# A change to a kernel

A Trainium2 kernel in raw Bass. Each change is traced through the code before it is run; then its result is given, and at the end why.

## The inputs

From the reference program:

~~~python
kernel_name = 'mk_flamingo_gated_d1_seqx_r4_0e168e'
~~~

The reference program's inputs, by name, type and shape:

~~~text
x: float32 [4, 1024, 256]
ctx_1024: float32 [4, 77, 256]
mask_BxS2_if1: int32 [4, 77]
g_xattn: float32 [1]
g_ffn: float32 [1]
L0_xattn_Wq: float32 [256, 256]
L0_xattn_Wk: float32 [256, 256]
L0_xattn_Wv: float32 [256, 256]
L0_xattn_Wo: float32 [256, 256]
L0_ffn_Wr: float32 [48, 256]
L0_ffn_W1: float32 [48, 4, 256, 256]
L0_ffn_b1: float32 [48, 4, 256]
L0_ffn_W2: float32 [48, 4, 256, 64]
L0_ffn_b2: float32 [48, 4, 64]
~~~

## The kernel

This version passes the check below. Parts that the changes do not touch are left out, as marked.

~~~python
from contextlib import ExitStack
import concourse.bass as bass
from concourse import mybir
F32 = mybir.dt.float32
BF16 = mybir.dt.bfloat16
I32 = mybir.dt.int32
U32 = mybir.dt.uint32
ALU = mybir.AluOpType
ACT = mybir.ActivationFunctionType
AX = mybir.AxisListType
one = bass.ds
P = 128
B, N, D = 4, 1024, 256
NK = 77
H, DK = 16, 16
DV = DK + 1
E, S, M, KO = 48, 4, 256, 64
KC = D // P
TOK = B * N
NT = TOK // P
CAP = int(1.5 * TOK / E)
EPS = 1e-5
HH = H // KC
FLAT = HH * NK
ROWS = 32
RG = P // ROWS
HR = ROWS // DK
WIDE = KC * HR * NK
PV_AT, LG_AT = WIDE, 512 - P
CH = 124
NCH = -(-FLAT // CH)
CHUNKS = (0, 1, 4, 2, 3)
HALF = N // 2
G2 = 64
LP = G2 + E
LT = 4
GT = LT // 2
NG = NT // LT
NL = 2 * NG
GB = NG // B
SORT = CAP.bit_length() - 1
ROUNDS = CAP // 8
RS = ROUNDS // LT
STEPS = NG * LT
W = 12
KEPT = 8
OVER_X = 3
WLOADS = 16 * (S + 1)
XG = 8
NM = S * 2
MASKED = 1e30
TAKEN = -3e38
GROUPS = ((0, 4), (4, 8), (8, 10))
TLAG, SLAG, DLAG, OLAG, GLAG = 1, 2, 3, 4, 5
SETS = NT // 8
PICK = GLAG + LT
META = 9
AHEAD = 6
LEAD = 3
ORDERING = list(enumerate((level, stage, part) for level in range(3) for stage in range(SORT + 1)
                          for part in range(2 if stage or level == 1 else 1)))
V_CTX = 1 + KC
V_KEPT = V_CTX + 9
V_VALUES = V_KEPT + 1 + B
V_KEPT_CTX = V_VALUES + KC
V_KEYS = V_KEPT_CTX + 1 + HR
V_BLOCKS = V_KEYS + NCH
V_PARAMS = V_BLOCKS + 3
C_IDENT, C_SHIFTED, C_EARLIER, C_HEADS, C_ALL = 2, 4, 6, 9, 14
C_READY = C_ALL + 11
C_MERGE = C_READY + 5
A_GATE = 1
A_KEYS = A_GATE + HR
MERGE_LIM, MERGE_SUM, MERGE_PLACE = 21, 39, 58
def chunk(i):
    a = CH * i
    n = min(CH, FLAT - a)
    return a, n, a // NK, (a + n - 1) // NK - a // NK + 1
def paced(e, piece):
    free = NM * (e - W) + 2 * min(piece, S - 1) + 2
    return max(free, NM + (NM * (E - W + 8) * ((S + 1) * (e - W) + piece)) // ((S + 1) * (E - W)))
def there(k, lag):
    return not isinstance(k, int) or 0 <= k - lag < NT
def past(t, back):
    return not isinstance(t, int) or t >= back
def apart(eng, s, value):
    value = value if isinstance(value, int) else eng.to_reg(value)
    eng.wait_ge(s["ready"], 1)
    return value
def compare(dve, a, b, n, w, part):
    av, bv = (t[:, 0:n * CAP].rearrange("p (m t w) -> p m t w", t=2, w=w) for t in (a, b))
    return dve.tensor_tensor(bv[:, :, part, :], av[:, :, 0, :], av[:, :, 1, :], (ALU.max, ALU.min)[part])
def build(nc, x, ctx_in, mask, g_xattn, g_ffn, Wq, Wk, Wv, Wo, Wr, W1, b1, W2, b2, out):
    normed = nc.dram_tensor("normed", [TOK, D], F32, kind="Internal").ap()
    table = nc.dram_tensor("table", [E * NL * CAP, 2], F32, kind="Internal").ap()
    out_rows = out.rearrange("b n d -> (b n) d")
    with ExitStack() as ctx:
        def sb(name, shape, dt=F32):
            return ctx.enter_context(nc.sbuf_tensor(name, shape, dt))
        score_ps = ctx.enter_context(nc.psum_tensor("score_ps", [P, 4, 512], F32))
        bank = [ctx.enter_context(nc.psum_tensor(f"bank{i}", [P, 512], F32)) for i in range(4)]
        names = """ready ctx_in wk_in wv_in wts_in mask_in small_in consts v_prep a_prep p_prep
            stat1 aggr1 var1 rstd1 xn_ready xT_ps xT_sb q_ps q_sb s_ps top_done p_exp pt_ps pt_sb pv_ps den_done
            o_ready s_out p_sub oT_ps oT_sb y_ps x1_ready stat2 aggr2 var2 rstd2 x2_ready x2T_ps x2T_sb lg_ps lg_sb
            loaded eight places taken filed out_stored premerge ids_done merge exp_done turn table_stored slots_ready
            xg_ps xg_sb h_ps h_act y2_ps yT_sb back_ps yo_ready scattered""".split()
        s = {n: ctx.enter_context(nc.semaphore(n)) for n in names}
        x_in = [ctx.enter_context(nc.semaphore(f"x_in{i}")) for i in range(2 * B)]
        x2_stored = [ctx.enter_context(nc.semaphore(f"x2_stored{i}")) for i in range(2)]
        w_in = [ctx.enter_context(nc.semaphore(f"w_in{i}")) for i in range(W)]
        meta_in = [ctx.enter_context(nc.semaphore(f"meta_in{i}")) for i in range(W)]
        xg_in = [ctx.enter_context(nc.semaphore(f"xg_in{i}")) for i in range(XG)]
        xall = sb("xall", [P, NT, D])
        proj = sb("proj", [P, 4 * KC * D + B * KC * NCH * 3 * DV])
        wq, wk, wv, wo = (proj[:, i * KC * D:(i + 1) * KC * D].rearrange("p (k n) -> p k n", k=KC) for i in range(4))
# ... lines 116 to 145 left out
        after = B * D + KC * B * NK
# ... lines 147 to 151 left out
        x2 = sb("x2", [P, 2, D])
# ... lines 153 to 166 left out
        m8 = sb("m8", [LP, 2, RS, 8])
        i8 = sb("i8", [LP, 2, RS, 8], U32)
        lval = sb("lval", [LP, NG, CAP])
        lidx = sb("lidx", [LP, NG, CAP], BF16)
        logit_by_group = logit[:].rearrange("p (h c) -> p h c", h=GB)
        lval_by_step, lidx_by_step = (a[:].rearrange("p g (s w) -> p (g s) w", s=LT) for a in (lval, lidx))
        w1 = [sb(f"w1_{i}", [P, S, KC, M])[:] for i in range(KEPT)]
        w2 = [sb(f"w2_{i}", [P, S, 2, KO])[:] for i in range(KEPT)]
        W1S, W2S = S * KC * M, S * 2 * KO
# ... lines 176 to 183 left out
        slot_of = sb("slot_of", [P, E], U32)
        meta = sb("meta", [P, E, 2])
        hT = probT[:, :, 0:NM, :]
        xg = [xn[:, 0, :], xn[:, 1, :]] + [t[:, a].rearrange("p c t -> p (c t)") for t in (qT, oT, x2T) for a in range(2)]
        xgT, yo = xT, x2
        yT = o_sb[:].rearrange("p a (c t) -> p a c t", c=S // 2)
        listbase_i = sb("listbase_i", [LP, NG], I32)
        listbase = sb("listbase", [LP, NG])
        late = probT[0:LP].rearrange("p a q t -> p (a q t)")
        ids_f = late[:, 0:NG * CAP].rearrange("p (l c) -> p l c", l=NG)
        slot_i, base_i, slot_f, base_f = (late[:, NG * CAP + i * CAP:NG * CAP + (i + 1) * CAP] for i in range(4))
        both = sb("both", [LP, E])
        lim = sb("lim", [LP, 2])
        wz = sb("wz", [LP, 2])
# ... lines 198 to 205 left out
        at = [0]
        def take(n):
            at[0] += n
            return free[:, at[0] - n:at[0]]
        above, at_least, vexp = (take(NG * CAP).rearrange("p (l c) -> p l c", l=NG) for _ in range(3))
        ahead_a, ahead_b = take(3 * CAP), take(3 * CAP)
        sort_a, sort_b = take(CAP), take(CAP)
        lower, expo, place = take(CAP)[0:E], take(CAP)[0:E], take(CAP)
        best = sort_a[0:E]
        tab = prob[0:LP].rearrange("p a f -> p (a f)")[:, 0:NG * CAP * 2].rearrange("p (l c w) -> p l c w", l=NG, w=2)
        xpairs = xall[:].rearrange("p (n u) d -> p n u d", u=2)
# ... lines 217 to 227 left out
        def _(sp):
# ... lines 229 to 232 left out
            def load_w1(e, *slices):
                for sl in slices or range(S):
                    sp.dma_start(w1[e % W][:, sl], W1[e][sl].rearrange("(p c) m -> p c m", c=KC)
                                 ).then_inc(w_in[e % W], 16)
            def load_w2(e):
                sp.dma_start(w2[e % W], W2[e].rearrange("s (p c) k -> p s c k", c=2)).then_inc(w_in[e % W], 16)
            def store_normed(b, j, u):
                sp.wait_ge(s["x2_ready"], 8 * b + 2 * j + u + 1)
                sp.dma_start(normed[one((8 * b + j + 4 * u) * P, P)], x2[:, u, :]).then_inc(x2_stored[u], 16)
            for dst, src, sem in ((wk, Wk, "wk_in"), (None, None, "ctx_in"), (wv, Wv, "wv_in"), (wq, Wq, "wts_in"),
                                  (wo, Wo, "wts_in")):
                if dst is None:
                    sp.dma_start(ctx_sb, ctx_in.rearrange("b k d -> k b d")).then_inc(s[sem], 16)
                else:
                    sp.dma_start(dst, src.rearrange("(k p) n -> p k n", p=P)).then_inc(s[sem], 16)
            load_x(0, 0)
            for i in range(1, 2 * B):
                load_x(i // 2, i % 2)
            for e in range(KEPT):
                load_w1(e)
                load_w2(e)
            with sp.Fori(0, B) as b:
                with sp.Fori(0, 4) as j:
                    store_normed(b, j, 0)
                    store_normed(b, j, 1)
                for u in range(2):
                    sp.dma_start(out[one(b, 1)][0][u * HALF:(u + 1) * HALF].rearrange("(j p) d -> p j d", p=P),
                                 xpairs[:, one(4 * b, 4), u, :]).then_inc(s["out_stored"], 16)
            sp.wait_ge(s["lg_ps"], NT)
            for e in range(KEPT + OVER_X, W):
                load_w1(e)
                load_w2(e)
            sp.wait_ge(s["out_stored"], 16 * 2 * B)
            for e in range(KEPT, KEPT + OVER_X):
                load_w1(e)
                load_w2(e)
            for e in range(W, E):
                for sl in range(S):
                    sp.wait_ge(s["h_act"], paced(e, sl))
                    load_w1(e, sl)
                sp.wait_ge(s["h_act"], paced(e, S))
                sp.wait_ge(s["y2_ps"], e - W + 1)
                load_w2(e)
            sp.wait_ge(s["out_stored"], 16 * 2 * B)
        @block.gpsimd
        def _(pool):
            made = [0]
            def make(ins):
                made[0] += 1
                ins.then_inc(s["consts"], 1)
                pool.wait_ge(s["consts"], made[0])
# ... lines 284 to 319 left out
            def normalise(t, u, ln, i, to, done):
                pool.tensor_scalar(to[:, u, :], xall[:, t, :], ln[1][:, i, 0:1], ln[3][:, i, 0:1], ALU.subtract,
                                   ALU.mult).then_inc(s[done], 1)
            def file(q, v):
                pool.wait_ge(s["places"], RS * q + RS)
                pool.tensor_copy(lval_by_step[:, q:q + 1, :], m8[:, v:v + 1].rearrange("p a r w -> p a (r w)")
                                 ).then_inc(s["filed"], 1)
                pool.tensor_copy(lidx_by_step[:, q:q + 1, :], i8[:, v:v + 1].rearrange("p a r w -> p a (r w)")
                                 ).then_inc(s["filed"], 1)
            def first_rstd(g):
                rstd(g, SETS * g, SETS, ln1, "aggr1", SETS * g + SETS, "var1", "rstd1")
            def subtract_top(t):
# ... lines 332 to 336 left out
            def step(k):
                if there(k, GLAG):
                    t = k - GLAG
                    rstd(2 * t, t % 2, 1, ln2, "aggr2", t + 1, "var2", "var2")
                    pool.wait_ge(s["var2"], 2 * t + 2)
                    pool.tensor_scalar(ln2[3][:, t % 2, 1:2], ln2[1][:, t % 2, 0:1], ln2[3][:, t % 2, 0:1], -1.0, ALU.mult,
                                       ALU.mult).then_inc(s["rstd2"], 1)
                if there(k, SLAG):
                    subtract_top(k - SLAG)
                if there(k, 0):
                    if k >= 2:
                        pool.wait_ge(s["xT_ps"], k - 1)
                    pool.wait_ge(s["rstd1"], k // SETS + 1)
                    normalise(k, k % 2, ln1, k, xn, "xn_ready")
                if k + 1 < NT // SETS:
                    first_rstd(k + 1)
                if past(k, PICK + 1):
                    file(k - PICK - 1, (k - PICK - 1) % 2)
            first_rstd(0)
            for k in range(NT + GLAG):
                step(k)
            q = NT + GLAG - PICK - 1
# ... lines 359 to 363 left out
            make(pool.tensor_copy(slot_f, slot_i.bitcast(I32)))
            make(pool.tensor_copy(base_f[0:E], base_i[0:E].bitcast(I32)))
            assert made[0] == C_MERGE
            for q in range(STEPS - LT, STEPS):
                file(q, q % 2)
            pool.wait_ge(s["filed"], 2 * STEPS + 4)
            pool.tensor_tensor(ids_f, lidx[:], listbase[:].rearrange("p (l a) -> p l a", a=1)
                               .broadcast_to([LP, NG, CAP]), ALU.add).then_inc(s["ids_done"], 1)
            pool.wait_ge(s["ids_done"], 1)
            pool.tensor_copy(tab[:, :, :, 0].bitcast(U32), ids_f).then_inc(s["ids_done"], 1)
            def gather_meta(e):
                pool.indirect_dma_start(meta[:, e, :], None, table,
                                        bass.IndirectOffsetOnAxis(ap=slot_of[:, e:e + 1], axis=0)
                                        ).then_inc(meta_in[e % W], 16)
            def gather_tokens(e):
                pool.wait_ge(meta_in[e % W], 16 * (e // W) + 16)
                if e >= XG:
                    pool.wait_ge(s["xg_ps"], e - XG + 1)
                pool.indirect_dma_start(xg[e % XG], None, normed,
                                        bass.IndirectOffsetOnAxis(ap=meta[:, e, 0:1].bitcast(U32), axis=0)
                                        ).then_inc(xg_in[e % XG], 16)
            def scatter(e):
                pool.wait_ge(s["yo_ready"], e + 1)
                if e:
                    pool.wait_ge(s["scattered"], 16 * e)
                pool.indirect_dma_start(out_rows, bass.IndirectOffsetOnAxis(ap=meta[:, e, 0:1].bitcast(U32), axis=0),
                                        yo[:, e % 2, :], None, compute_op=ALU.add).then_inc(s["scattered"], 16)
            pool.wait_ge(s["slots_ready"], 1)
            pool.wait_ge(s["table_stored"], 32)
            for u in range(2):
                pool.wait_ge(x2_stored[u], 16 * NT // 2)
            pool.wait_ge(s["out_stored"], 16 * 2 * B)
            for e in range(LEAD):
                gather_meta(e)
            for e in range(AHEAD):
                gather_tokens(e)
                if e + LEAD < META:
                    gather_meta(e + LEAD)
            for e in range(E):
                if e + AHEAD < E:
                    gather_tokens(e + AHEAD)
                scatter(e)
                if e + META < E:
                    gather_meta(e + META)
            pool.wait_ge(s["scattered"], 16 * E)
        @block.vector
        def _(dve):
            prep = [0]
            def link(ins, more=False):
                prep[0] += 1
                ins.then_inc(s["v_prep"], 1)
                if not more:
                    dve.wait_ge(s["v_prep"], prep[0])
# ... lines 417 to 474 left out
                dve.tensor_copy(work[:, 0:1, :], logit_by_group[:, g % GB:g % GB + 1, :]).then_inc(s["loaded"], 1)
            def most_of(q, at, rr):
                r, v = RS * at + rr, at % 2
                if r == 0:
                    dve.wait_ge(s["loaded"], apart(dve, s, q // LT + 3))
                else:
                    dve.wait_ge(s["taken"], apart(dve, s, (ROUNDS - 1) * (q // LT) + r + 1))
                if rr == 0:
                    dve.wait_ge(s["filed"], apart(dve, s, 2 * q + 2))
                dve.max(m8[:, v, rr, :], work[:, r % 3, :]).then_inc(s["eight"], 1)
            def take_out(q, at, rr):
                r, v = RS * at + rr, at % 2
                if r + 1 == ROUNDS:
                    return places_of(q, at, rr)
                if r > 1:
                    dve.wait_ge(s["places"], apart(dve, s, RS * q + rr - 1))
                dve.wait_ge(s["eight"], apart(dve, s, RS * q + rr + 1))
                dve.match_replace(work[:, (r + 1) % 3, :], m8[:, v, rr, :], work[:, r % 3, :], TAKEN
                                  ).then_inc(s["taken"], 1)
            def places_of(q, at, rr):
                if rr < 0:
                    q, at, rr = q - 1, at - 1, rr + RS
                r, v = RS * at + rr, at % 2
                if r < 0:
                    return
                dve.wait_ge(s["eight"], apart(dve, s, RS * q + rr + 1))
                dve.max_index(i8[:, v, rr, :], m8[:, v, rr, :], work[:, r % 3, :]).then_inc(s["places"], 1)
            def statistics(g):
                if g % 2 == 0:
                    for i in range(2):
                        dve.wait_ge(x_in[g + i], 16)
                for i in range(SETS):
                    if g:
                        dve.wait_ge(s["aggr1"], SETS * (g - 1) + i + 1)
                    dve.bn_stats(ln1[0][:, i, :], xall[:, SETS * g + i, :]).then_inc(s["stat1"], 1)
                for i in range(SETS):
                    dve.wait_ge(s["stat1"], SETS * g + i + 1)
                    dve.bn_aggr(ln1[1][:, SETS * g + i, :], ln1[0][:, i, :]).then_inc(s["aggr1"], 1)
# ... lines 513 to 519 left out
            def weighted(t):
                v = t % 2
                pv = pv_psum.rearrange("p c (h d) -> p c h d", d=DV)
                inverse = den[:, v, :].rearrange("p (c h a) -> p c h a", c=KC, a=1)
                dve.wait_ge(s["pv_ps"], KC * t + KC)
                dve.reciprocal(inverse, pv[:, :, :, DK:DV]).then_inc(s["den_done"], 1)
                dve.wait_ge(s["den_done"], t + 1)
                if t >= 2:
                    dve.wait_ge(s["oT_ps"], t - 1)
                dve.tensor_tensor(o_sb[:, v, :].rearrange("p (c h d) -> p c h d", c=KC, d=DK), pv[:, :, :, 0:DK],
                                  inverse.broadcast_to([P, KC, HH, DK]), ALU.mult).then_inc(s["o_ready"], 1)
            def first_sum(t):
                dve.wait_ge(s["y_ps"], t + 1)
                dve.scalar_tensor_tensor(out=xall[:, t:t + 1, :], in0=y_psum.rearrange("p (a d) -> p a d", a=1),
                                         scalar=gate[:, 0:1], in1=xall[:, t:t + 1, :], op0=ALU.mult,
                                         op1=ALU.add).then_inc(s["x1_ready"], 1)
            def second_stats(t):
                dve.wait_ge(s["x1_ready"], t + 1)
                dve.bn_stats(ln2[0][:, t % 2, :], xall[:, t:t + 1, :]).then_inc(s["stat2"], 1)
            def second_aggr(t):
                dve.wait_ge(s["stat2"], t + 1)
                dve.bn_aggr(ln2[1][:, t % 2, :], ln2[0][:, t % 2, :]).then_inc(s["aggr2"], 1)
            def step(k):
                q, at = k - PICK, (k - PICK) % LT
                picking = k >= PICK
                if there(k, SLAG):
                    tops(k - SLAG)
                if picking:
                    if at == 0:
                        load_logits(q // LT)
                    most_of(q, at, 0)
                    take_out(q, at, 0)
                    most_of(q, at, 1)
                    places_of(q, at, -1)
                    take_out(q, at, 1)
                    places_of(q, at, 0)
                    most_of(q, at, 2)
                if there(k, DLAG):
                    weighted(k - DLAG)
                if picking:
                    places_of(q, at, 1)
                    take_out(q, at, 2)
                if there(k, OLAG):
                    first_sum(k - OLAG)
                if picking:
                    most_of(q, at, 3)
                if there(k, OLAG):
                    second_stats(k - OLAG)
                if picking:
                    places_of(q, at, 2)
                if there(k, OLAG):
                    second_aggr(k - OLAG)
                if picking:
                    take_out(q, at, 3)
            def last_step(k):
                q, at = k - PICK, (k - PICK) % LT
                most_of(q, at, 0)
                places_of(q, at, -1)
                take_out(q, at, 0)
                order_some()
                if there(k, OLAG):
                    first_sum(k - OLAG)
                most_of(q, at, 1)
                if there(k, OLAG):
                    second_stats(k - OLAG)
                places_of(q, at, 0)
                if there(k, OLAG):
                    second_aggr(k - OLAG)
                take_out(q, at, 1)
                order_some()
                most_of(q, at, 2)
                places_of(q, at, 1)
                if there(k, DLAG):
                    weighted(k - DLAG)
                take_out(q, at, 2)
                order_some()
                most_of(q, at, 3)
                places_of(q, at, 2)
                order_some()
                take_out(q, at, 3)
                order_some()
            ordering = iter(ORDERING)
            def order_some():
                i, (level, stage, part) = next(ordering, (None, (None, None, None)))
                if i is None:
                    return
                if i == 0:
                    dve.wait_ge(s["filed"], 2 * (STEPS - 2 * LT) + 4)
                elif part == 0:
                    dve.wait_ge(s["premerge"], i)
                a, b = (ahead_a, ahead_b) if stage % 2 else (ahead_b, ahead_a)
                n = (3, 2, 1)[level]
                if stage:
                    ins = compare(dve, a, b, n, CAP >> stage, part)
                elif level == 0:
                    ins = dve.tensor_tensor(b[:].rearrange("p (n c) -> p n c", n=n), lval[:, 0:6:2, :],
                                            lval[:, 1:6:2, ::-1], ALU.max)
                elif part == 0:
                    ins = dve.tensor_tensor(b[:, 0:CAP], a[:, 0:CAP], a[:, CAP:2 * CAP][:, ::-1], ALU.max)
                else:
                    dve.wait_ge(s["filed"], 2 * (STEPS - LT) + 4)
                    ins = dve.tensor_tensor(b[:, CAP:2 * CAP], a[:, 2 * CAP:3 * CAP], lval[:, 6, ::-1], ALU.max)
                ins.then_inc(s["premerge"], 1)
            statistics(0)
            for k in range(NT + SLAG):
                if k == 2:
# ... lines 626 to 632 left out
            for at in range(LT):
                for rr in range(RS):
                    q = STEPS - LT + at
                    most_of(q, at, rr)
                    places_of(q, at, rr - 1)
                    take_out(q, at, rr)
                    order_some()
                    order_some()
            assert next(ordering, None) is None
            merged = [0]
            def then(ins, more=False):
                merged[0] += 1
                ins.then_inc(s["merge"], 1)
                if not more:
                    dve.wait_ge(s["merge"], merged[0])
            dve.wait_ge(s["premerge"], len(ORDERING))
            dve.wait_ge(s["filed"], 2 * STEPS + 4)
            dve.wait_ge(s["consts"], C_MERGE)
            then(dve.tensor_tensor(sort_a, ahead_b[:, 0:CAP], lval[:, NG - 1, ::-1], ALU.max))
            for stage in range(SORT):
                for part in range(2):
                    then(compare(dve, *((sort_b, sort_a) if stage % 2 else (sort_a, sort_b)), 1, CAP >> stage + 1,
# ... lines 655 to 666 left out
            def by_list(t, half):
                return t[:].rearrange("p k (b u h) -> p k b u h", b=B, u=2)[:, :, :, half, :]
            def of_half(t, half):
                return t[G2 * half:G2 * half + E].rearrange("p k (b h) -> p k b h", b=B)
# ... lines 671 to 697 left out
            sums(2, 3, cut[:, 0, :])
            for half in range(2):
                then(dve.tensor_copy(of_half(cuts, half), by_list(cut, half)), half == 0)
            for g in range(NG):
                then(dve.tensor_scalar(above[:, g, :], slot_f, cuts[:, 0, g:g + 1], cuts[:, 1, g:g + 1], ALU.is_ge,
                                       ALU.mult), g + 1 < NG)
            then(dve.tensor_reduce(place, above.rearrange("p l c -> p c l"), AX.X, ALU.add))
            then(dve.tensor_tensor(place, place, base_f, ALU.add))
            assert merged[0] == MERGE_PLACE, merged[0]
            dve.wait_ge(s["turn"], 1)
            dve.tensor_copy(slot_of[:], bank[0][:, 0:E]).then_inc(s["slots_ready"], 1)
            def turned(e):
                dve.wait_ge(s["xg_ps"], e + 1)
                dve.tensor_copy(xgT[:, e % 2, :, :], bank[2][:, D * (e % 2):D * (e % 2) + D]
                                .rearrange("p (c t) -> p c t", c=KC)).then_inc(s["xg_sb"], 1)
            def biased(e):
# ... lines 714 to 716 left out
                for c in range(S // 2):
                    dve.tensor_scalar(yT[:, e % 2, c, :], bank[3 - 2 * (e % 2)][:, c * P:(c + 1) * P],
                                      b2T[:, c, e:e + 1], None, ALU.add).then_inc(s["yT_sb"], 1)
            def weigh(e):
                dve.wait_ge(s["back_ps"], e + 1)
                if e >= 2:
                    dve.wait_ge(s["scattered"], 16 * (e - 1))
                dve.tensor_scalar(yo[:, e % 2, :], bank[0][:, 0:D], meta[:, e, 1:2], None, ALU.mult
                                  ).then_inc(s["yo_ready"], 1)
# ... lines 726 to 735 left out
        def _(act):
# ... lines 737 to 754 left out
            def step(k, u):
                def turn_out(t, v, ready, src, dst, done, scale=1.0):
                    act.wait_ge(s[ready], t + 1)
                    act.activation(dst[:, v, :, :], src.rearrange("p (c t) -> p c t", c=KC), ACT.Copy, scale=scale
                                   ).then_inc(s[done], 1)
                def probs_out(g):
                    t, v = k - DLAG, (u + DLAG) % 2
                    q0, q1 = GROUPS[g]
                    act.wait_ge(s["pt_ps"], 3 * t + g + 1)
                    act.activation(probT[0:CH, v, q0:q1, :], bank[g % 2][0:CH, 0:P * (q1 - q0)]
                                   .rearrange("p (q t) -> p q t", t=P), ACT.Copy).then_inc(s["pt_sb"], 1)
                if there(k, SLAG):
                    t, v = k - SLAG, (u + SLAG) % 2
                    act.wait_ge(s["s_ps"], t + 1)
                    if t >= 2:
                        act.wait_ge(s["pt_ps"], 3 * (t - 1))
                    act.activation(prob[:, v, :].rearrange("p (c g x) -> p g c x", c=KC, g=RG), score_out, ACT.Copy
                                   ).then_inc(s["s_out"], 1)
                if there(k, TLAG):
                    turn_out(k - TLAG, (u + TLAG) % 2, "xT_ps", xt_ps, xT, "xT_sb")
                if k >= NT + SLAG and there(k, OLAG):
                    turn_out(k - OLAG, (u + OLAG) % 2, "oT_ps", ot_ps, oT, "oT_sb")
                if there(k, DLAG):
                    probs_out(0)
                    probs_out(1)
                if there(k, GLAG):
                    t, v = k - GLAG, (u + GLAG) % 2
                    if t >= 2:
                        act.wait_ge(s["x2T_ps"], t - 1)
                        act.wait_ge(x2_stored[v], 8 * (t - v))
                    act.wait_ge(s["rstd2"], t + 1)
                    act.activation(x2[:, v, :], xall[:, t, :], ACT.Identity, bias=ln2[3][:, v, 1:2],
                                   scale=ln2[3][:, v, 0:1]).then_inc(s["x2_ready"], 1)
                if k < NT + SLAG and there(k, OLAG):
                    turn_out(k - OLAG, (u + OLAG) % 2, "oT_ps", ot_ps, oT, "oT_sb")
                if there(k, DLAG):
                    probs_out(2)
                if there(k, GLAG):
                    turn_out(k - GLAG, (u + GLAG) % 2, "x2T_ps", xt_ps, x2T, "x2T_sb")
                if there(k, TLAG):
                    turn_out(k - TLAG, (u + TLAG) % 2, "q_ps", q_psum, qT, "q_sb", -DK ** -0.5)
                if there(k, GLAG):
                    t, v = k - GLAG, (u + GLAG) % 2
                    act.wait_ge(s["lg_ps"], t + 1)
                    if t >= 8:
                        act.wait_ge(s["loaded"], t // LT + 1)
                    j = t // 2 % 4
                    act.activation(logit[G2 * v:G2 * v + E, j * P:j * P + P], lg_psum[G2 * v:G2 * v + E, :], ACT.Copy
                                   ).then_inc(s["lg_sb"], 1)
                if there(k, SLAG):
                    t, v = k - SLAG, (u + SLAG) % 2
                    act.wait_ge(s["p_sub"], t + 1)
                    act.activation(prob[:, v, :], prob[:, v, :], ACT.Exp).then_inc(s["p_exp"], 1)
            for k in range(NT + GLAG):
                step(k, k % 2)
            act.wait_ge(s["merge"], MERGE_LIM)
            act.activation(expo, best, ACT.Exp, bias=lim[0:E, 1:2], accum_out=wz[0:E, 1:2]).then_inc(s["exp_done"], 1)
            act.activation(vexp, lval[:], ACT.Exp, bias=lim[:, 1:2]).then_inc(s["exp_done"], 1)
            act.wait_ge(s["exp_done"], 2)
            act.wait_ge(s["merge"], MERGE_SUM)
            act.activation(tab[:, :, :, 1], vexp, ACT.Copy, scale=wz[:, 0:1]).then_inc(s["exp_done"], 1)
            act.wait_ge(s["ids_done"], 2)
            act.wait_ge(s["exp_done"], 3)
            rows = table.rearrange("(e b u c) w -> u e b (c w)", e=E, b=B, u=2)
            for half in range(2):
                act.dma_start(rows[half], tab[G2 * half:G2 * half + E].rearrange("p (b h) c w -> p b (h c w)", b=B)
                              ).then_inc(s["table_stored"], 16)
            act.preload_act_table(ACT.Gelu)
            for e in range(E):
# ... lines 824 to 832 left out
        def _(pe):
# ... lines 834 to 1008 left out
            for k in range(NT + GLAG):
                if k == SLAG:
                    pe.wait_ge(s["v_prep"], V_PARAMS)
                    pe.wait_ge(s["consts"], C_ALL)
                step(k, k % 8)
            pe.wait_ge(s["merge"], MERGE_PLACE)
            pe.matmul(bank[0][:, 0:E], place, both[:], start=True, stop=True).then_inc(s["turn"], 1)
            def turn_tokens(e):
                pe.wait_ge(xg_in[e % XG], 16 * (e // XG) + 16)
                if e >= 2:
                    pe.wait_ge(s["xg_sb"], e - 1)
# ... lines 1020 to 1022 left out
                mm.then_inc(s["xg_ps"], 1)
            def hidden(e, half):
                if half == 0:
                    pe.wait_ge(s["xg_sb"], e + 1)
# ... lines 1027 to 1067 left out
_INS = ["x", "ctx_1024", "mask_BxS2_if1", "g_xattn", "g_ffn", "L0_xattn_Wq", "L0_xattn_Wk", "L0_xattn_Wv",
        "L0_xattn_Wo", "L0_ffn_Wr", "L0_ffn_W1", "L0_ffn_b1", "L0_ffn_W2", "L0_ffn_b2"]
def kernel(**inputs):
# ... lines 1071 to 1076 left out
    for name in _INS:
        a = _np.ascontiguousarray(inputs[name])
        arrays[f"in_{name}_dram"] = a
        args.append(nc.dram_tensor(f"in_{name}_dram", a.shape, _mybir.dt.from_np(a.dtype), kind="ExternalInput").ap())
    args.append(nc.dram_tensor("out_0_dram", (B, N, D), F32, kind="ExternalOutput").ap())
# ... lines 1082 to 1085 left out
~~~

## The check

Each version is built for the chip and then run in the instruction-level simulator with its race detector on. The run must end, and the outputs must be finite and agree with the reference within bounds. A version can fail by a data race, a semaphore race, a deadlock, NaN or inf, wrong values, a read of memory that it has not written, or a refusal by the build. The simulator fills memory that was never written with NaN and refuses most reads of bytes that still belong to an earlier tile. The race detector takes semaphore waits and drains, with what follows from them, as order. Queue order serves between TensorE's matmuls and transposes, except in the row-tile case below; on another engine it does not order a compute instruction's write after an earlier compute instruction's read, whatever the distance. It also counts as data races, when nothing orders them, two engines on one PSUM bank and 32-partition quadrant, reads included; two matmuls from different row tiles of one tiling mode into one bank and quadrant; and two Pool instructions in which different Q7 cores both read or both write the same 16 partitions, the cores being counted from each operand's start partition. A wait on an engine's compute instruction covers its earlier compute instructions. Most reads of SBUF or PSUM bytes last written under another tensor's name are refused, padding included.

## Change 1, to the kernel above

~~~diff
--- before.py
+++ after.py
@@ -54,11 +54,11 @@
 TLAG, SLAG, DLAG, OLAG, GLAG = 1, 2, 3, 4, 5
 SETS = NT // 8
 PICK = GLAG + LT
-META = 9
-AHEAD = 6
-LEAD = 3
-ORDERING = list(enumerate((level, stage, part) for level in range(3) for stage in range(SORT + 1)
-                          for part in range(2 if stage or level == 1 else 1)))
+META = 7
+EARLY = 5
+JUMP = 6
+FIRST = 6
+FOLD = 1 + 2 * SORT
 V_CTX = 1 + KC
 V_KEPT = V_CTX + 9
 V_VALUES = V_KEPT + 1 + B
@@ -71,7 +71,7 @@
 C_MERGE = C_READY + 5
 A_GATE = 1
 A_KEYS = A_GATE + HR
-MERGE_LIM, MERGE_SUM, MERGE_PLACE = 21, 39, 58
+MERGE_LIM, MERGE_SUM, MERGE_CUTS = 21, 39, 48
 def chunk(i):
     a = CH * i
     n = min(CH, FLAT - a)
@@ -93,6 +93,7 @@
 def build(nc, x, ctx_in, mask, g_xattn, g_ffn, Wq, Wk, Wv, Wo, Wr, W1, b1, W2, b2, out):
     normed = nc.dram_tensor("normed", [TOK, D], F32, kind="Internal").ap()
     table = nc.dram_tensor("table", [E * NL * CAP, 2], F32, kind="Internal").ap()
+    idtab = nc.dram_tensor("idtab", [E * NL * CAP, 1], U32, kind="Internal").ap()
     out_rows = out.rearrange("b n d -> (b n) d")
     with ExitStack() as ctx:
         def sb(name, shape, dt=F32):
@@ -102,13 +103,14 @@
         names = """ready ctx_in wk_in wv_in wts_in mask_in small_in consts v_prep a_prep p_prep
             stat1 aggr1 var1 rstd1 xn_ready xT_ps xT_sb q_ps q_sb s_ps top_done p_exp pt_ps pt_sb pv_ps den_done
             o_ready s_out p_sub oT_ps oT_sb y_ps x1_ready stat2 aggr2 var2 rstd2 x2_ready x2T_ps x2T_sb lg_ps lg_sb
-            loaded eight places taken filed out_stored premerge ids_done merge exp_done turn table_stored slots_ready
+            loaded eight places taken filed out_stored premerge tab_ids ids_stored merge exp_done turn table_stored slots_ready
             xg_ps xg_sb h_ps h_act y2_ps yT_sb back_ps yo_ready scattered""".split()
         s = {n: ctx.enter_context(nc.semaphore(n)) for n in names}
         x_in = [ctx.enter_context(nc.semaphore(f"x_in{i}")) for i in range(2 * B)]
         x2_stored = [ctx.enter_context(nc.semaphore(f"x2_stored{i}")) for i in range(2)]
         w_in = [ctx.enter_context(nc.semaphore(f"w_in{i}")) for i in range(W)]
         meta_in = [ctx.enter_context(nc.semaphore(f"meta_in{i}")) for i in range(W)]
+        first_in = [ctx.enter_context(nc.semaphore(f"first_in{i}")) for i in range(FIRST)]
         xg_in = [ctx.enter_context(nc.semaphore(f"xg_in{i}")) for i in range(XG)]
         xall = sb("xall", [P, NT, D])
         proj = sb("proj", [P, 4 * KC * D + B * KC * NCH * 3 * DV])
@@ -167,9 +169,10 @@
         m8 = sb("m8", [LP, 2, RS, 8])
         i8 = sb("i8", [LP, 2, RS, 8], U32)
         lval = sb("lval", [LP, NG, CAP])
-        lidx = sb("lidx", [LP, NG, CAP], BF16)
+        ids = sb("ids", [LP, NG, CAP], U32)
+        first = sb("first", [P, FIRST], U32)
         logit_by_group = logit[:].rearrange("p (h c) -> p h c", h=GB)
-        lval_by_step, lidx_by_step = (a[:].rearrange("p g (s w) -> p (g s) w", s=LT) for a in (lval, lidx))
+        lval_by_step, ids_by_step = (a[:].rearrange("p g (s w) -> p (g s) w", s=LT) for a in (lval, ids))
         w1 = [sb(f"w1_{i}", [P, S, KC, M])[:] for i in range(KEPT)]
         w2 = [sb(f"w2_{i}", [P, S, 2, KO])[:] for i in range(KEPT)]
         W1S, W2S = S * KC * M, S * 2 * KO
@@ -190,8 +193,7 @@
         listbase_i = sb("listbase_i", [LP, NG], I32)
         listbase = sb("listbase", [LP, NG])
         late = probT[0:LP].rearrange("p a q t -> p (a q t)")
-        ids_f = late[:, 0:NG * CAP].rearrange("p (l c) -> p l c", l=NG)
-        slot_i, base_i, slot_f, base_f = (late[:, NG * CAP + i * CAP:NG * CAP + (i + 1) * CAP] for i in range(4))
+        slot_i, base_i, slot_f, base_f = (late[:, i * CAP:(i + 1) * CAP] for i in range(4))
         both = sb("both", [LP, E])
         lim = sb("lim", [LP, 2])
         wz = sb("wz", [LP, 2])
@@ -208,9 +210,9 @@
             at[0] += n
             return free[:, at[0] - n:at[0]]
         above, at_least, vexp = (take(NG * CAP).rearrange("p (l c) -> p l c", l=NG) for _ in range(3))
-        ahead_a, ahead_b = take(3 * CAP), take(3 * CAP)
+        folds = take(CAP), take(CAP)
         sort_a, sort_b = take(CAP), take(CAP)
-        lower, expo, place = take(CAP)[0:E], take(CAP)[0:E], take(CAP)
+        lower, expo = take(CAP)[0:E], take(CAP)[0:E]
         best = sort_a[0:E]
         tab = prob[0:LP].rearrange("p a f -> p (a f)")[:, 0:NG * CAP * 2].rearrange("p (l c w) -> p l c w", l=NG, w=2)
         xpairs = xall[:].rearrange("p (n u) d -> p n u d", u=2)
@@ -238,7 +240,7 @@
                 sp.dma_start(w2[e % W], W2[e].rearrange("s (p c) k -> p s c k", c=2)).then_inc(w_in[e % W], 16)
             def store_normed(b, j, u):
                 sp.wait_ge(s["x2_ready"], 8 * b + 2 * j + u + 1)
-                sp.dma_start(normed[one((8 * b + j + 4 * u) * P, P)], x2[:, u, :]).then_inc(x2_stored[u], 16)
+                sp.dma_start(normed[(8 * b + j + 4 * u) * P:(8 * b + j + 4 * u + 1) * P], x2[:, u, :]).then_inc(x2_stored[u], 16)
             for dst, src, sem in ((wk, Wk, "wk_in"), (None, None, "ctx_in"), (wv, Wv, "wv_in"), (wq, Wq, "wts_in"),
                                   (wo, Wo, "wts_in")):
                 if dst is None:
@@ -251,13 +253,21 @@
             for e in range(KEPT):
                 load_w1(e)
                 load_w2(e)
-            with sp.Fori(0, B) as b:
-                with sp.Fori(0, 4) as j:
+            def store_ids(g):
+                sp.wait_ge(s["filed"], 2 * LT * (g + 1) + 4)
+                rows = idtab.rearrange("(e b u h c) w -> b h u e (c w)", e=E, b=B, u=2, h=GB)[g // GB][g % GB]
+                for half in range(2):
+                    sp.dma_start(rows[half], ids[G2 * half:G2 * half + E, g, :]).then_inc(s["ids_stored"], 16)
+            for b in range(B):
+                for j in range(4):
                     store_normed(b, j, 0)
                     store_normed(b, j, 1)
+                    t = 8 * b + 2 * j
+                    if t % LT == 2 and t >= PICK + 1:
+                        store_ids((t - PICK - 1) // LT)
                 for u in range(2):
-                    sp.dma_start(out[one(b, 1)][0][u * HALF:(u + 1) * HALF].rearrange("(j p) d -> p j d", p=P),
-                                 xpairs[:, one(4 * b, 4), u, :]).then_inc(s["out_stored"], 16)
+                    sp.dma_start(out[b][u * HALF:(u + 1) * HALF].rearrange("(j p) d -> p j d", p=P),
+                                 xpairs[:, 4 * b:4 * b + 4, u, :]).then_inc(s["out_stored"], 16)
             sp.wait_ge(s["lg_ps"], NT)
             for e in range(KEPT + OVER_X, W):
                 load_w1(e)
@@ -266,6 +276,8 @@
             for e in range(KEPT, KEPT + OVER_X):
                 load_w1(e)
                 load_w2(e)
+            for g in range((NT - PICK) // LT, NG):
+                store_ids(g)
             for e in range(W, E):
                 for sl in range(S):
                     sp.wait_ge(s["h_act"], paced(e, sl))
@@ -324,8 +336,23 @@
                 pool.wait_ge(s["places"], RS * q + RS)
                 pool.tensor_copy(lval_by_step[:, q:q + 1, :], m8[:, v:v + 1].rearrange("p a r w -> p a (r w)")
                                  ).then_inc(s["filed"], 1)
-                pool.tensor_copy(lidx_by_step[:, q:q + 1, :], i8[:, v:v + 1].rearrange("p a r w -> p a (r w)")
-                                 ).then_inc(s["filed"], 1)
+                pool.tensor_scalar(ids_by_step[:, q:q + 1, :], i8[:, v:v + 1].rearrange("p a r w -> p a (r w)"),
+                                   listbase[:, q // LT:q // LT + 1], None, ALU.add).then_inc(s["filed"], 1)
+            folded = [0]
+            def fold_some(n):
+                for i in range(folded[0], min(folded[0] + n, FOLD * (NG - 2))):
+                    l, stage, part = 1 + i // FOLD, (i % FOLD + 1) // 2, (i % FOLD + 1) % 2
+                    a, b = folds[(stage + 1) % 2], folds[stage % 2]
+                    if stage == 0:
+                        pool.wait_ge(s["filed"], 2 * LT * (l + 1) + 4)
+                    if i and (stage == 0 or part == 0):
+                        pool.wait_ge(s["premerge"], i)
+                    if stage == 0:
+                        ins = pool.tensor_tensor(b, a if l > 1 else lval[:, 0, :], lval[:, l, ::-1], ALU.max)
+                    else:
+                        ins = compare(pool, a, b, 1, CAP >> stage, part)
+                    ins.then_inc(s["premerge"], 1)
+                    folded[0] += 1
             def first_rstd(g):
                 rstd(g, SETS * g, SETS, ln1, "aggr1", SETS * g + SETS, "var1", "rstd1")
             def subtract_top(t):
@@ -352,6 +379,8 @@
                     first_rstd(k + 1)
                 if past(k, PICK + 1):
                     file(k - PICK - 1, (k - PICK - 1) % 2)
+                if past(k, PICK + 2 * LT + 1):
+                    fold_some(4)
             first_rstd(0)
             for k in range(NT + GLAG):
                 step(k)
@@ -364,23 +393,33 @@
             make(pool.tensor_copy(slot_f, slot_i.bitcast(I32)))
             make(pool.tensor_copy(base_f[0:E], base_i[0:E].bitcast(I32)))
             assert made[0] == C_MERGE
-            for q in range(STEPS - LT, STEPS):
+            fold_some(FOLD * (NG - 2))
+            file(STEPS - LT, 0)
+            def table_ids(a, b):
+                pool.wait_ge(s["filed"], 2 * LT * b + 4)
+                pool.tensor_copy(tab[:, a:b, :, 0].bitcast(U32), ids[:, a:b, :]).then_inc(s["tab_ids"], 1)
+            pool.wait_ge(s["pt_ps"], len(GROUPS) * NT)
+            table_ids(0, NG - 1)
+            for q in range(STEPS - LT + 1, STEPS):
                 file(q, q % 2)
-            pool.wait_ge(s["filed"], 2 * STEPS + 4)
-            pool.tensor_tensor(ids_f, lidx[:], listbase[:].rearrange("p (l a) -> p l a", a=1)
-                               .broadcast_to([LP, NG, CAP]), ALU.add).then_inc(s["ids_done"], 1)
-            pool.wait_ge(s["ids_done"], 1)
-            pool.tensor_copy(tab[:, :, :, 0].bitcast(U32), ids_f).then_inc(s["ids_done"], 1)
+            table_ids(NG - 1, NG)
+            def gather_ids(e):
+                pool.indirect_dma_start(first[:, e:e + 1], None, idtab,
+                                        bass.IndirectOffsetOnAxis(ap=slot_of[:, e:e + 1], axis=0)
+                                        ).then_inc(first_in[e], 16)
             def gather_meta(e):
                 pool.indirect_dma_start(meta[:, e, :], None, table,
                                         bass.IndirectOffsetOnAxis(ap=slot_of[:, e:e + 1], axis=0)
                                         ).then_inc(meta_in[e % W], 16)
             def gather_tokens(e):
-                pool.wait_ge(meta_in[e % W], 16 * (e // W) + 16)
+                if e < FIRST:
+                    pool.wait_ge(first_in[e], 16)
+                else:
+                    pool.wait_ge(meta_in[e % W], 16 * (e // W) + 16)
                 if e >= XG:
                     pool.wait_ge(s["xg_ps"], e - XG + 1)
-                pool.indirect_dma_start(xg[e % XG], None, normed,
-                                        bass.IndirectOffsetOnAxis(ap=meta[:, e, 0:1].bitcast(U32), axis=0)
+                rows = first[:, e:e + 1] if e < FIRST else meta[:, e, 0:1].bitcast(U32)
+                pool.indirect_dma_start(xg[e % XG], None, normed, bass.IndirectOffsetOnAxis(ap=rows, axis=0)
                                         ).then_inc(xg_in[e % XG], 16)
             def scatter(e):
                 pool.wait_ge(s["yo_ready"], e + 1)
@@ -389,22 +428,30 @@
                 pool.indirect_dma_start(out_rows, bass.IndirectOffsetOnAxis(ap=meta[:, e, 0:1].bitcast(U32), axis=0),
                                         yo[:, e % 2, :], None, compute_op=ALU.add).then_inc(s["scattered"], 16)
             pool.wait_ge(s["slots_ready"], 1)
-            pool.wait_ge(s["table_stored"], 32)
+            pool.wait_ge(s["ids_stored"], 16 * 2 * NG)
             for u in range(2):
                 pool.wait_ge(x2_stored[u], 16 * NT // 2)
+            for e in range(3):
+                gather_ids(e)
+            for e in range(4):
+                gather_tokens(e)
+                if e + 3 < FIRST:
+                    gather_ids(e + 3)
+            pool.wait_ge(s["table_stored"], 32)
+            gather_meta(0)
+            gather_tokens(4)
+            gather_meta(1)
             pool.wait_ge(s["out_stored"], 16 * 2 * B)
-            for e in range(LEAD):
-                gather_meta(e)
-            for e in range(AHEAD):
-                gather_tokens(e)
-                if e + LEAD < META:
-                    gather_meta(e + LEAD)
             for e in range(E):
-                if e + AHEAD < E:
-                    gather_tokens(e + AHEAD)
+                for i in range(e + EARLY + (e > JUMP), min(e + EARLY + 1 + (e >= JUMP), E)):
+                    gather_tokens(i)
                 scatter(e)
-                if e + META < E:
-                    gather_meta(e + META)
+                if e == 0:
+                    gather_meta(FIRST)
+                for i in range(e + META + (e > FIRST - 2), min(e + META + 1 + (e >= FIRST - 2), E)):
+                    gather_meta(i)
+                if e + 2 < FIRST:
+                    gather_meta(e + 2)
             pool.wait_ge(s["scattered"], 16 * E)
         @block.vector
         def _(dve):
@@ -576,7 +623,6 @@
                 most_of(q, at, 0)
                 places_of(q, at, -1)
                 take_out(q, at, 0)
-                order_some()
                 if there(k, OLAG):
                     first_sum(k - OLAG)
                 most_of(q, at, 1)
@@ -586,40 +632,14 @@
                 if there(k, OLAG):
                     second_aggr(k - OLAG)
                 take_out(q, at, 1)
-                order_some()
                 most_of(q, at, 2)
                 places_of(q, at, 1)
                 if there(k, DLAG):
                     weighted(k - DLAG)
                 take_out(q, at, 2)
-                order_some()
                 most_of(q, at, 3)
                 places_of(q, at, 2)
-                order_some()
                 take_out(q, at, 3)
-                order_some()
-            ordering = iter(ORDERING)
-            def order_some():
-                i, (level, stage, part) = next(ordering, (None, (None, None, None)))
-                if i is None:
-                    return
-                if i == 0:
-                    dve.wait_ge(s["filed"], 2 * (STEPS - 2 * LT) + 4)
-                elif part == 0:
-                    dve.wait_ge(s["premerge"], i)
-                a, b = (ahead_a, ahead_b) if stage % 2 else (ahead_b, ahead_a)
-                n = (3, 2, 1)[level]
-                if stage:
-                    ins = compare(dve, a, b, n, CAP >> stage, part)
-                elif level == 0:
-                    ins = dve.tensor_tensor(b[:].rearrange("p (n c) -> p n c", n=n), lval[:, 0:6:2, :],
-                                            lval[:, 1:6:2, ::-1], ALU.max)
-                elif part == 0:
-                    ins = dve.tensor_tensor(b[:, 0:CAP], a[:, 0:CAP], a[:, CAP:2 * CAP][:, ::-1], ALU.max)
-                else:
-                    dve.wait_ge(s["filed"], 2 * (STEPS - LT) + 4)
-                    ins = dve.tensor_tensor(b[:, CAP:2 * CAP], a[:, 2 * CAP:3 * CAP], lval[:, 6, ::-1], ALU.max)
-                ins.then_inc(s["premerge"], 1)
             statistics(0)
             for k in range(NT + SLAG):
                 if k == 2:
@@ -636,19 +656,16 @@
                     most_of(q, at, rr)
                     places_of(q, at, rr - 1)
                     take_out(q, at, rr)
-                    order_some()
-                    order_some()
-            assert next(ordering, None) is None
             merged = [0]
             def then(ins, more=False):
                 merged[0] += 1
                 ins.then_inc(s["merge"], 1)
                 if not more:
                     dve.wait_ge(s["merge"], merged[0])
-            dve.wait_ge(s["premerge"], len(ORDERING))
+            dve.wait_ge(s["premerge"], FOLD * (NG - 2))
             dve.wait_ge(s["filed"], 2 * STEPS + 4)
             dve.wait_ge(s["consts"], C_MERGE)
-            then(dve.tensor_tensor(sort_a, ahead_b[:, 0:CAP], lval[:, NG - 1, ::-1], ALU.max))
+            then(dve.tensor_tensor(sort_a, folds[SORT % 2], lval[:, NG - 1, ::-1], ALU.max))
             for stage in range(SORT):
                 for part in range(2):
                     then(compare(dve, *((sort_b, sort_a) if stage % 2 else (sort_a, sort_b)), 1, CAP >> stage + 1,
@@ -698,12 +715,10 @@
             sums(2, 3, cut[:, 0, :])
             for half in range(2):
                 then(dve.tensor_copy(of_half(cuts, half), by_list(cut, half)), half == 0)
+            assert merged[0] == MERGE_CUTS, merged[0]
             for g in range(NG):
                 then(dve.tensor_scalar(above[:, g, :], slot_f, cuts[:, 0, g:g + 1], cuts[:, 1, g:g + 1], ALU.is_ge,
-                                       ALU.mult), g + 1 < NG)
-            then(dve.tensor_reduce(place, above.rearrange("p l c -> p c l"), AX.X, ALU.add))
-            then(dve.tensor_tensor(place, place, base_f, ALU.add))
-            assert merged[0] == MERGE_PLACE, merged[0]
+                                       ALU.mult), True)
             dve.wait_ge(s["turn"], 1)
             dve.tensor_copy(slot_of[:], bank[0][:, 0:E]).then_inc(s["slots_ready"], 1)
             def turned(e):
@@ -719,6 +734,8 @@
                                       b2T[:, c, e:e + 1], None, ALU.add).then_inc(s["yT_sb"], 1)
             def weigh(e):
                 dve.wait_ge(s["back_ps"], e + 1)
+                if e < FIRST:
+                    dve.wait_ge(meta_in[e], 16)
                 if e >= 2:
                     dve.wait_ge(s["scattered"], 16 * (e - 1))
                 dve.tensor_scalar(yo[:, e % 2, :], bank[0][:, 0:D], meta[:, e, 1:2], None, ALU.mult
@@ -813,7 +830,7 @@
             act.wait_ge(s["exp_done"], 2)
             act.wait_ge(s["merge"], MERGE_SUM)
             act.activation(tab[:, :, :, 1], vexp, ACT.Copy, scale=wz[:, 0:1]).then_inc(s["exp_done"], 1)
-            act.wait_ge(s["ids_done"], 2)
+            act.wait_ge(s["tab_ids"], 2)
             act.wait_ge(s["exp_done"], 3)
             rows = table.rearrange("(e b u c) w -> u e b (c w)", e=E, b=B, u=2)
             for half in range(2):
@@ -1011,8 +1028,12 @@
                     pe.wait_ge(s["v_prep"], V_PARAMS)
                     pe.wait_ge(s["consts"], C_ALL)
                 step(k, k % 8)
-            pe.wait_ge(s["merge"], MERGE_PLACE)
-            pe.matmul(bank[0][:, 0:E], place, both[:], start=True, stop=True).then_inc(s["turn"], 1)
+            pe.wait_ge(s["consts"], C_MERGE)
+            pe.matmul(bank[0][:, 0:E], base_f, both[:], start=True, stop=False)
+            for g in range(NG):
+                pe.wait_ge(s["merge"], MERGE_CUTS + g + 1)
+                mm = pe.matmul(bank[0][:, 0:E], above[:, g, :], both[:], start=False, stop=(g + 1 == NG))
+            mm.then_inc(s["turn"], 1)
             def turn_tokens(e):
                 pe.wait_ge(xg_in[e % XG], 16 * (e // XG) + 16)
                 if e >= 2:
~~~

### Trace

1. The diff, hunk by hunk.
 - Constants: META 7, EARLY, JUMP, FIRST = 6, FOLD = 1 + 2*SORT; MERGE_PLACE becomes MERGE_CUTS = 48.
 - DRAM `idtab` is new. Semaphores `tab_ids`, `ids_stored` and `first_in` are new; `ids_done` goes.
 - `lidx` (BF16) becomes `ids` (U32), and `first` is new. `slot_i..base_f` move to columns 0..511 of `late`.
 - `ahead_a/b` become `folds`; `place` goes.
 - SP: dynamic loops are unrolled and `store_ids` is added.
 - Pool: `file` adds `listbase`. `fold_some` runs in `step` and after it. `table_ids`, `gather_ids` and the gather schedule are new.
 - DVE: `order_some` goes, the merge reads `folds`, the place sum goes, and `weigh` waits on `meta_in`.
 - ACT waits `tab_ids`. PE accumulates the slot sum in bank 0 over nine matmuls.

2. Sizes. TOK = 4096, NT = 32, CAP = 128, SORT = 7, ROUNDS = 16, RS = 4, LT = 4, NG = 8, NL = 16, STEPS = 32, GLAG = 5, PICK = 9, FOLD = 15. The Pool loop is `for k in range(NT + GLAG)`, k = 0..36.

3. Base of `filed`. Each `file(q, v)` adds 2. DVE waits `2 * q + 2` before reusing buffer q % 2. At q = 2 that is 6, which must mean file(0) has finished, so 4 increments come from elsewhere (unseen). The old final wait `2 * STEPS + 4` = 68 agrees with 64 + 4. After file(q), `filed` is 2q + 6.

4. `file` operands. `i8` U32 plus a `[LP, 1]` fp32 scalar into U32: no PSUM is involved and the values stay below 4096, exact in fp32. Is `listbase` written before k = 10? Its writer is not printed. Between C_READY and C_MERGE there are five `make` calls. Two are printed and the other three fall in lines 359 to 363. The old `tensor_tensor(place, place, base_f)` read all 112 rows of `base_f`, while only `base_f[0:E]` is copied, so two iotas and a clear of `base_f` would account for those three. Nothing printed shows `listbase` late, but this stays an inference.

5. `fold_some`, the data flow. i = 0 gives l = 1, stage 0, reads `lval[:, 0, :]` and writes folds[0]. i = 1 and 2 are stage 1 parts 0 and 1, from folds[0] to folds[1]. i = 14 is stage 7 part 1, into folds[1]. i = 15 is l = 2, stage 0, reading folds[1]. Each stage start waits `premerge >= i`, so both earlier parts have finished. The end is folds[SORT % 2] = folds[1] after 90 instructions, and DVE waits 90. The sort itself is sound.

6. `fold_some`, the waits against Pool's own progress. `if past(k, PICK + 2 * LT + 1): fold_some(4)` starts at k = 18. Trip k therefore issues i = 4(k-18) .. 4(k-18)+3. Stage 0 of list l waits `filed >= 2 * LT * (l + 1) + 4`. In the same trip `file(k - PICK - 1, ...)` has just been issued, so `filed` can reach 2(k-10) + 6.
 - l = 1: i = 0, k = 18, needs 20, has 22.
 - l = 2: i = 15, k = 21 (12..15), needs 28, has 28.
 - l = 3: i = 30, k = 25 (28..31), needs 36, has 36.
 - l = 4: i = 45, k = 29 (44..47), needs 44, has 44.
 - l = 5: i = 60, k = 33 (60..63), needs 52, has 52.
 - l = 6: i = 75, k = 36 (72..75), needs 60, has 2*26 + 6 = 58.
 Does the last one block? `range(folded[0], min(folded[0] + n, ...))` at folded = 72 is range(72, 76), bounded by 90, so i = 75 is included. Its l is 1 + 75 // 15 = 6 and its stage is 0.

7. Who can raise `filed` from 58 to 60? Only file(27). That is a Pool instruction, and `q = NT + GLAG - PICK - 1` = 27 is set after the loop, followed later by file(28) and the range from 29. Trip k = 36 files q = 26. So Pool waits, inside trip 36, for two increments that stand behind that wait on its own queue. The other known increments are the four of the base; a larger base would break DVE's buffer-reuse wait of step 3. Pool never leaves this wait.

8. What follows from it. DVE at q = 29 needs `filed >= 60` in `most_of`, so DVE stops too. `slots_ready` is never reached, and SP waits on `h_act` or on `filed` in `store_ids`. This is a standing deadlock on every schedule.

9. `store_ids` coverage. In the loop t % 4 == 2 and t >= 10 give t = 10, 14, 18, 22, 26, 30, so g = 0..5. Afterwards `range((NT - PICK) // LT, NG)` = range(5, 8). Group 5 is stored twice. The total is 9 * 2 * 16 = 288, while Pool waits 256. Sixteen of eighteen DMAs satisfy that wait, so a group 7 store could still be in flight when `gather_ids` reads `idtab`. The Trainium skill's DMA page says a shared count does not tell which transfers landed. This is a second real fault, but its read lies behind the hang. The second write of group 5 is issued before the hang is declared. It comes after SP waits `out_stored >= 128`, whose last DMAs were issued after the first write. Whether the detector counts that as order is not settled here.

10. Could SP's new waits block earlier? At t = 10 SP needs filed 12, i.e. file(3) at k = 13, while x2 tile 11 comes at k = 16. At t = 30 it needs 52, file(23) at k = 33. Neither blocks.

11. `folds` live in `free`, whose backing lines are left out. Pool now writes there from k = 18 instead of after k = 35. Whether live operands lie there cannot be read.

12. PE slot sum. One start, eight accumulations, waits 49..56. `MERGE_CUTS` = 58 - 8 - 2 = 48 agrees. The `base_f` matmul waits only C_MERGE, and other tenants of bank 0 are partly unseen. `hT` overlaps `slot_f`, but its write follows `slots_ready`. Layout `(e b u h c)` agrees with the table's `(e b u c)`.

13. Weighing. The wait at k = 36, i = 75 (60 needed, 58 possible) is certain on every schedule. The double store of group 5 and its short count give a data race, possible as an earlier report only if the two DRAM writes are taken as unordered. The forecast is a deadlock on Pool, with a data race as the runner-up.

Verdict before the run: it deadlocks (chance of passing: 3 in 100).

### Result

The version was refused by the build.

~~~text
AssertionError: tensor_tensor on nc.gpsimd: max with in0 dt.float32, in1 dt.float32 and out dt.float32 has no Pool-engine datapath: with a floating-point out the Pool engine runs only pow, or add, subtract and mult on floating-point inputs (neuron-cc: NCC_IBIR766 "the Pool engine only supports pow/add/subtract/mult for float TensorTensor", or NCC_IXCG966 / NCC_IXCG083 when in0 is a 32- or 64-bit integer); use nc.vector.tensor_tensor
  line 289, in build: @block.gpsimd
  line 386, in _: step(k)
  line 383, in step: fold_some(4)
  line 351, in fold_some: ins = pool.tensor_tensor(b, a if l > 1 else lval[:, 0, :], lval[:, l, ::-1], ALU.max)
~~~

## Trying a fix

The message says that the Pool engine has no datapath for `max` in a `tensor_tensor` on float32; with a floating-point output it runs only pow, add, subtract and mult. Change 1 moved the list folding from `order_some` on DVE to `fold_some` on Pool. The build stops at its first instruction, `ALU.max` over `lval`, first reached at k = 18. `compare(pool, ...)` has the same slip with `ALU.max` and `ALU.min`. The folding needs an engine with these operations and must finish its 90 instructions before the merge. DVE has them and ran the earlier folding; moving it there also removes the Pool self-wait of step 7. Step 9's slip is mended as well: groups 0 to 5 are stored inside the loop, so the later range must start at 6.

~~~diff
--- before.py
+++ after.py
@@ -277,5 +277,5 @@
                 load_w1(e)
                 load_w2(e)
-            for g in range((NT - PICK) // LT, NG):
+            for g in range((NT - PICK + 1) // LT, NG):
                 store_ids(g)
             for e in range(W, E):
@@ -339,19 +339,4 @@
                 pool.tensor_scalar(ids_by_step[:, q:q + 1, :], i8[:, v:v + 1].rearrange("p a r w -> p a (r w)"),
                                    listbase[:, q // LT:q // LT + 1], None, ALU.add).then_inc(s["filed"], 1)
-            folded = [0]
-            def fold_some(n):
-                for i in range(folded[0], min(folded[0] + n, FOLD * (NG - 2))):
-                    l, stage, part = 1 + i // FOLD, (i % FOLD + 1) // 2, (i % FOLD + 1) % 2
-                    a, b = folds[(stage + 1) % 2], folds[stage % 2]
-                    if stage == 0:
-                        pool.wait_ge(s["filed"], 2 * LT * (l + 1) + 4)
-                    if i and (stage == 0 or part == 0):
-                        pool.wait_ge(s["premerge"], i)
-                    if stage == 0:
-                        ins = pool.tensor_tensor(b, a if l > 1 else lval[:, 0, :], lval[:, l, ::-1], ALU.max)
-                    else:
-                        ins = compare(pool, a, b, 1, CAP >> stage, part)
-                    ins.then_inc(s["premerge"], 1)
-                    folded[0] += 1
             def first_rstd(g):
                 rstd(g, SETS * g, SETS, ln1, "aggr1", SETS * g + SETS, "var1", "rstd1")
@@ -380,6 +365,4 @@
                 if past(k, PICK + 1):
                     file(k - PICK - 1, (k - PICK - 1) % 2)
-                if past(k, PICK + 2 * LT + 1):
-                    fold_some(4)
             first_rstd(0)
             for k in range(NT + GLAG):
@@ -394,5 +377,4 @@
             make(pool.tensor_copy(base_f[0:E], base_i[0:E].bitcast(I32)))
             assert made[0] == C_MERGE
-            fold_some(FOLD * (NG - 2))
             file(STEPS - LT, 0)
             def table_ids(a, b):
@@ -641,4 +623,20 @@
                 places_of(q, at, 2)
                 take_out(q, at, 3)
+                fold_some(10)
+            folded = [0]
+            def fold_some(n):
+                for i in range(folded[0], min(folded[0] + n, FOLD * (NG - 2))):
+                    l, stage, part = 1 + i // FOLD, (i % FOLD + 1) // 2, (i % FOLD + 1) % 2
+                    a, b = folds[(stage + 1) % 2], folds[stage % 2]
+                    if stage == 0:
+                        dve.wait_ge(s["filed"], 2 * LT * max(l + 1, NG - 2) + 4)
+                    if i and (stage == 0 or part == 0):
+                        dve.wait_ge(s["premerge"], i)
+                    if stage == 0:
+                        ins = dve.tensor_tensor(b, a if l > 1 else lval[:, 0, :], lval[:, l, ::-1], ALU.max)
+                    else:
+                        ins = compare(dve, a, b, 1, CAP >> stage, part)
+                    ins.then_inc(s["premerge"], 1)
+                    folded[0] += 1
             statistics(0)
             for k in range(NT + SLAG):
@@ -657,4 +655,6 @@
                     places_of(q, at, rr - 1)
                     take_out(q, at, rr)
+                    fold_some(4)
+            fold_some(FOLD * (NG - 2))
             merged = [0]
             def then(ins, more=False):
~~~

Every fold instruction now runs on DVE. The first waits `filed` 52, as the earlier folding did, so `folds` is written no sooner in the kernel than `ahead_a` was. List 6 waits for 60, which needs only places DVE has already issued, and the final call completes 90. `store_ids` now gives 256. The remaining risk is hidden faults in the rest of change 1: bank 0's earlier tenants, the moved `slot_f`, and the new gather order. Those counts recount cleanly where printed. Chance of passing: 68 in 100.

The patched version passed the check.

The run bears out the cause. It also shows that step 7's block is gone. That step 9's surplus stores are gone follows from the later range, which now starts at 6. The patched version was not run on a chip. The patch cures the fault and gives up the folding inside Pool's loop. Its floor of `filed` 52 is above what the data of lists 1 to 4 asks, and no run tested it alone. Where `last_step` is called is guessed from left-out lines.

## Why change 1 failed

The deciding rule comes from the message: it is a limit of the Pool engine by operation and dtype, so no wait or reordering could make these lines legal there. The same rule meets the later stages in `compare`, whose min is outside the permitted set too. Before the change these lines were protected by their engine: `order_some` issued them with `dve.tensor_tensor` and `compare(dve, ...)`, and the printed Pool `tensor_tensor` used `ALU.add`.

On a chip. The build refuses this version, so no program exists and nothing reaches a chip.

The trace in hindsight. Step 5 went wrong. It checked slots and `premerge` counts of `fold_some` and ended "The sort itself is sound", without asking whether Pool has max or min in floating point. The hunk moves `ALU.max` from `dve.tensor_tensor` to `pool.tensor_tensor`, and every Pool arithmetic instruction printed before used subtract, mult or add. That contrast called for an operand check before any semaphore count.

The counts of steps 6 and 7 hold. The deadlock that they find was not run; it lies behind the refusal. In the patched version the wait for `filed` 60 is on the Vector queue, so file(27) no longer stands behind it on the Pool queue.

Step 9's second fault is real by arithmetic (not run): groups 0..5, then 5..7, make 18 DMAs against a wait for 16. The patched version does not have it, since `(NT - PICK + 1) // LT` is 6.

Step 11's "instead of after k = 35" rests on no printed line. The old `order_some` first waited for `filed` 52, which by step 6's count file(23) gives in Pool's trip k = 33, and where `last_step` begins is left out.

To carry over. When a change moves an elementwise instruction from the Vector engine to Pool, check its ALU operation and dtypes against what Pool can run before counting semaphores: by this message, a Pool `tensor_tensor` with a floating-point output may only be pow, or add, subtract or mult on floating-point inputs, so max and min are refused.
